# A change to a kernel

A Trainium2 kernel in raw Bass. Each change is traced through the code before it is run; then its result is given, and at the end why.

## The inputs

The reference program's inputs, by name, type and shape:

~~~text
x: float32 [4, 512, 256]
ctx_1024: float32 [4, 512, 256]
g_xattn: float32 [1]
g_ffn: float32 [1]
L0_xattn_Wq: float32 [256, 256]
L0_xattn_bq: float32 [256]
L0_xattn_Wk: float32 [256, 256]
L0_xattn_bk: float32 [256]
L0_xattn_Wv: float32 [256, 256]
L0_xattn_bv: float32 [256]
L0_xattn_Wo: float32 [256, 256]
L0_xattn_bo: float32 [256]
L0_ffn_w_router: float32 [256, 8]
L0_ffn_fc1_w: float32 [8, 256, 512]
L0_ffn_fc2_w: float32 [8, 256, 256]
L0_ffn_gate_w: float32 [256, 512]
L0_ffn_up_w: float32 [256, 512]
L0_ffn_down_w: float32 [512, 256]
~~~

## The kernel

This version passes the check below. Parts that the changes do not touch are left out, as marked.

~~~python
from contextlib import ExitStack
import concourse.bass as bass
from concourse import mybir
P = 128
ALU = mybir.AluOpType
ACT = mybir.ActivationFunctionType
AX = mybir.AxisListType
F32 = mybir.dt.float32
F32R = mybir.dt.float32r
U32 = mybir.dt.uint32
I32 = mybir.dt.int32
def flamingo_layer(nc, x, ctxT, g_xattn, g_ffn, WqT, bq, WkT, bk, WvT, bv, WoT, bo,
                   w_router, fc1_w, fc2_w, gate_w, up_w, down_w, out):
    B, S, D = x.shape
    H = 16
    DK = D // H
    T = B * S
    NT = T // P
    TB = S // P
    DC = D // P
# ... lines 21 to 25 left out
    G = 4
# ... lines 27 to 33 left out
    KS = TERMS * DK
    KM = KS + 2
    VW = 2 * DK
    VS = DK + 1
# ... lines 38 to 50 left out
    q_scr = nc.dram_tensor("q_parts", (B, 2, D, S), F32, kind="Internal").ap()
    k_scr = nc.dram_tensor("k_parts", (B, 2, D, S), F32, kind="Internal").ap()
    TURNED = GROUPS - 2
    r_scr = nc.dram_tensor("o_scales", (TURNED, G, S), F32, kind="Internal").ap()
# ... lines 55 to 60 left out
    with ExitStack() as stack:
        def sb(name, shape, dt=F32):
            return stack.enter_context(nc.sbuf_tensor(name, shape, dt))
        def sem(name):
            return stack.enter_context(nc.semaphore(name))
        def sems(name, n):
            return [sem(f"{name}{i}") for i in range(n)]
        ident = sb("ident", [P, P])
        before = sb("before", [P, P])
        ones = sb("ones", [P, P])
        W = {n: sb(f"w_{n}", [P, DC, D]) for n in "qkvo"}
# ... lines 72 to 86 left out
        CH = sb("CH", [P, NT, DT])
        ZERO = sb("ZERO", [P, DT])
        stats = sb("stats", [P, NT, 6])
        mv = sb("mv", [P, NT, 2])
        var_eps = sb("var_eps", [P, NT])
        rstd = sb("rstd", [P, NT])
        minus_half = sb("minus_half", [P, NT])
        with nc.sbuf_tensor("QK", [P, 8192], F32R) as QK:
            pass
        R1 = sb("R1", [P, 8192])
        R2 = sb("R2", [P, 8192])
        R3 = sb("R3", [P, 8192])
        R4 = sb("R4", [P, NT * VROW + 1024])
        PS = stack.enter_context(nc.psum_tensor("PS", [P, 8, 512], F32))
        fc1 = R3[:, :].rearrange("p (c e n) -> p c e n", c=DC, e=E)
        XN = R2[:, 0:2048].rearrange("p (s t d) -> p s t d", s=2, t=TB)
        XNT = R2[:, 2048:4096].rearrange("p (s c n) -> p s c n", s=2, c=DC)
        CT = R2[:, 4096:6144].rearrange("p (s c n) -> p s c n", s=2, c=DC)
        QP = R3[:, 4096:8192].rearrange("p (j a n) -> p j a n", j=4, a=2)
        QS = [QK[:, 1024 * g:1024 * (g + 1)].rearrange("p (h n) -> p h n", h=2) for g in range(NG)]
        KST = [QK[:, 4096 + 1024 * g:4096 + 1024 * (g + 1)].rearrange("p (h n) -> p h n", h=2) for g in range(NG)]
        PT = R2[:, :].rearrange("p (k h n) -> p k h n", k=TB, h=G)
        VA = R4[:, 0:NT * VROW].rearrange("p (t w) -> p t w", t=NT)
        PART = [R3[:, 2560 + 512 * n:2560 + 512 * (n + 1)] for n in range(TB - 1)]
        OT = [R4[:, NT * VROW + 512 * i:NT * VROW + 512 * (i + 1)] for i in range(2)]
        nmax = sb("nmax", [P, 2, G * TB])
        nmax_parts = sb("nmax_parts", [P, 2, 2, G * TB])
        mturned = sb("mturned", [P, 2, 2 * G * TB])
        mparts = sb("mparts", [2 * G * TB, 2, P])
# ... lines 116 to 122 stand in the diff
        H2T = R1[:, 0:4096].rearrange("p (c n) -> p c n", c=DC)
        SG = R2[:, 4096:5120].rearrange("p (s n) -> p s n", s=2)
        HS = R1[:, 4096:8192].rearrange("p (s c n) -> p s c n", s=2, c=IC)
        XG = R4[:, 3072:3072 + UN * DT].rearrange("p (s d) -> p s d", s=UN)
        XGT = R4[:, 768:1536].rearrange("p (s d) -> p s d", s=UN)
        HE = R4[:, 1536:2304].rearrange("p (s d) -> p s d", s=UN)
        HET = R4[:, 2304:3072].rearrange("p (s d) -> p s d", s=UN)
        SE = R2[:, 5120:5888].rearrange("p (s d) -> p s d", s=UN)
        YE = R2[:, 5888:6656].rearrange("p (s d) -> p s d", s=UN)
        FU1 = R2[:, 0:4096].rearrange("p (g c n) -> p g c n", g=UP, c=DC)
        FU2 = R1[:, 4096:6144].rearrange("p (g c n) -> p g c n", g=UP, c=IE // P)
        GA = R3[:, :].rearrange("p (t k d) -> p t k d", t=NT, k=2)
        LG = sb("LG", [P, NT, E])
        mx8 = sb("mx8", [P, NT, 8])
        ix8 = sb("ix8", [P, NT, 8], U32)
        ixf = sb("ixf", [P, NT, 2])
        io8 = sb("io8", [P, E])
        io16 = sb("io16", [P, NT])
        io40 = sb("io40", [P, WHOLE])
        unit_at = sb("unit_at", [P, MIXED])
        unit_io = sb("unit_io", [1, 2, UP * MIXED])
        io4 = sb("io4", [P, UP])
        ecap = sb("ecap", [P, E])
        OH = sb("OH", [P, NT, 2, E])
        OHS = sb("OHS", [P, NT, E])
        PRE = sb("PRE", [P, NT + 1, E])
        RK = sb("RK", [P, TB, E])
        PM = sb("PM", [P, NT, 2, E])
        posf = sb("posf", [P, NT, 2])
# ... lines 152 to 168 left out
        eid = sb("eid", [1, WHOLE], I32)
        row = sb("row", [1, WHOLE], I32)
        unit_eid = sb("unit_eid", [1, UP * MIXED], I32)
        unit_row = sb("unit_row", [1, UP * MIXED], I32)
        pad = sb("pad", [1, E], I32)
        sc = sb("sc", [P, 4, NT])
        scg = sb("scg", [P, 2, NT])
        w_in = {n: sem(f"w_in_{n}") for n in ("q", "k", "v", "o", "router", "shared", "fc1", "fc2", "bias", "small")}
        x_in = sems("x_in", B)
        ct_in = sems("ct_in", 2)
        const_ready, consts, units_io = sem("const_ready"), sem("consts"), sem("units_io")
        fu1_dve, fu1_act, fu2_dve, fu2_act = (sem(n) for n in ("fu1_dve", "fu1_act", "fu2_dve", "fu2_act"))
        scaled = sem("scaled")
        ln_stats, ln_mv, ln_ve, ln_rstd = sem("ln_stats"), sem("ln_mv"), sem("ln_ve"), sem("ln_rstd")
        xn_ready, xt_done, xnt_ready = sem("xn_ready"), sem("xt_done"), sem("xnt_ready")
        qk_done, v_done = sem("qk_done"), sem("v_done")
        wq_scaled = sem("wq_scaled")
        high_ready, low_ready, full_ready = sem("high_ready"), sem("low_ready"), sem("full_ready")
        qp_out = sems("qp_out", 4)
        va_ready = sem("va_ready")
        bv_ready, bvo_done, bo_scaled = sem("bv_ready"), sem("bvo_done"), sem("bo_scaled")
        va_ones = sem("va_ones")
        ld_group = sems("ld_group", NG)
        kones = sem("kones")
        smax_done, max_ready = sems("smax_done", 2), sem("max_ready")
        high_max, split_ready, turned_max, m_ready = sem("high_max"), sem("split_ready"), sem("turned_max"), sem("m_ready")
        m_in = sems("m_in", 2)
        summed = sem("summed")
        st_done, exp_done, pv_done, sums_out = sems("st_done", 2), sem("exp_done"), sem("pv_done"), sem("sums_out")
# ... lines 198 to 204 stand in the diff
        tg_bo_ready, x_biased = sem("tg_bo_ready"), sem("x_biased")
        h2_ready, h2_t, lg_done, lg_ready = (sem(n) for n in ("h2_ready", "h2_t", "lg_done", "lg_ready"))
        dve_route, chosen, ranked, placed = sem("dve_route"), sem("chosen"), sem("ranked"), sem("placed")
        counted, table_ready, gap_ready, exp_sc = sem("counted"), sem("table_ready"), sem("gap_ready"), sem("exp_sc")
        tokens_in, token_of, dest_ready, combined = (sem(n) for n in ("tokens_in", "token_of", "dest_ready", "combined"))
        zero_ready, zero_out, padded, scattered = sem("zero_ready"), sem("zero_out"), sem("padded"), sem("scattered")
        gu_done, silu_ready, hs_ready, down_done, base_ready = (sem(n) for n in ("gu_done", "silu_ready", "hs_ready", "down_done", "base_ready"))
        xg_in = sems("xg_in", UN)
        xg_t, xgt_ready, h1_done, se_ready, he_ready, he1 = (sem(n) for n in ("xg_t", "xgt_ready", "h1_done", "se_ready", "he_ready", "he1"))
        he_t, het_ready, y_done, y_ready = (sem(n) for n in ("he_t", "het_ready", "y_done", "y_ready"))
        y_out = sems("y_out", UN)
        ga_in = sems("ga_in", B)
        tile_ready, out_done = sem("tile_ready"), sem("out_done")
        block = stack.enter_context(nc.Block())
        def wait(eng, s, n):
            if not isinstance(n, int) or n > 0:
                eng.wait_ge(s, n)
        def mixed(j):
            return j in MIXED_AT
        def rows_in(j):
            return sum(16 * UP if mixed(i) else 16 for i in range(j % UN, j + 1, UN))
        def table_column(j):
            return WHOLE + MIXED_AT.index(j) if mixed(j) else WHOLE_AT.index(j)
        def units(m):
            return range(UP * m, UP * (m + 1))
        STEPS = GROUPS * TB
        EARLY = 7 * G
        EARLY_J = ((0, 0, 0, 0), (0, 0, 0, 0), (2, 2, 4, 4), (4, 4, 4, 4))
        def max_tile(n):
# ... lines 234 to 250 left out
        def ring_bank(*name):
            return (TURN_OF[name] + 2) % 4
# ... lines 253 to 287 left out
        def ctt(b, c):
            n = DC * b + c
            return CTX[:, n, :] if n < TURNED // 2 else CTT
        def times(i):
            return 16 * (i // 2 + 1)
        def pack_heads(queue, i, heads, done):
            for j in heads:
                at = G * DK * (i % 2) + DK * j
                queue.dma_start(CTX[at:at + DK, i // 2, :], OT[i % 2][P // G * j:P // G * j + DK, :]).then_inc(done[i % 2], 16)
        @block.sync
        def _(sp):
            sp.dma_start(CT[:, 0, :, :], ctxT[:, 0:S].rearrange("(c p) n -> p c n", p=P)).then_inc(ct_in[0], 16)
            sp.dma_start(W["k"][:, :, :], WkT.rearrange("(c p) n -> p c n", p=P)).then_inc(w_in["k"], 16)
            sp.dma_start(W["q"][:, :, :], WqT.rearrange("(c p) n -> p c n", p=P)).then_inc(w_in["q"], 16)
            sp.dma_start(CT[:, 1, :, :], ctxT[:, S:2 * S].rearrange("(c p) n -> p c n", p=P)).then_inc(ct_in[1], 16)
# ... lines 303 to 310 left out
            sp.dma_start(W["o"][:, :, :], WoT.rearrange("(c p) n -> p c n", p=P)).then_inc(w_in["o"], 16)
# ... lines 312 to 320 left out
            def load_group(i, pieces=range(UNIT)):
                b, g = divmod(i, NG)
                if i >= NG:
                    for r in range(2):
                        sp.wait_ge(st_done[r], G // 2 * TB * (i - NG + 1))
                else:
                    sp.wait_ge(kones, g + 1)
                rows = slice(g * G * DK, (g + 1) * G * DK)
                for piece in pieces:
                    t, r = divmod(piece, 2)
                    at = slice(HALF * r + t * DK, HALF * r + (t + 1) * DK)
                    sp.dma_start(QS[g][at, :, :].bitcast(F32),
                                 q_scr[b, Q_PART[t], rows, :].rearrange("(h r d) n -> r d h n", r=2, d=DK)[r])\
                      .then_inc(ld_group[g], 16)
                    sp.dma_start(KST[g][at, :, :].bitcast(F32),
                                 k_scr[b, K_PART[t], rows, :].rearrange("(h r d) n -> r d h n", r=2, d=DK)[r])\
                      .then_inc(ld_group[g], 16)
            def load_max(i):
                sp.wait_ge(m_ready, TB * (i + 1))
                for part in range(2):
                    sp.dma_start(QS[i % NG][KS + part:P:HALF, :, :].bitcast(F32).rearrange("p h n -> p (h n)"),
                                 mparts[G * TB * part:G * TB * (part + 1), i % 2, :]).then_inc(m_in[i % 2], 16)
            def load_sums(i):
                sp.wait_ge(summed, (TB - 1) * (i + 1))
                sp.dma_start(DENS[:, i % 2, :], OT[i % 2][DK:P:P // G, :].rearrange("j (q n) -> j q n", n=G * TB)).then_inc(den_in[i % 2], 16)
            def store_scale(i):
                sp.wait_ge(scale_ready, i + 1)
                sp.dma_start(r_scr[i].rearrange("j (q n) -> (j q) n", n=G * TB), SCALE[:, i % 2, :]).then_inc(scale_out[i % 2], 16)
            def load_scale(i):
# ... lines 350 to 358 stand in the diff
                    sp.dma_start(fc1[:, c, e, :], fc1_w[e, c * P:(c + 1) * P, :].rearrange("e p n -> p e n"))\
                      .then_inc(w_in["fc1"], 16)
                for c in range(IE // P):
                    sp.dma_start(fc2[:, c, e, :], fc2_w[e, c * P:(c + 1) * P, :].rearrange("e p n -> p e n"))\
                      .then_inc(w_in["fc2"], 16)
            EXPERTS_AT = {GROUPS - NG: (0,), GROUPS - 2: (1, 2)}
            store_parts(0)
            parts_stored(0)
            load_group(0)
            store_parts(1)
            load_group(1)
            store_parts(2)
            load_group(2, range(0, 4))
            load_max(0)
            load_group(2, range(4, UNIT))
            load_group(3)
            store_parts(3)
            for i in range(GROUPS):
                if i and (i + 3) % NG == 0 and i + 3 < GROUPS:
                    parts_stored((i + 3) // NG)
                if 0 < i and i + 3 < GROUPS:
                    load_group(i + 3, (0, 1))
                    sp.wait_ge(exp_done, G * (TB * i + 1))
                    load_group(i + 3, range(2, UNIT))
                if i + 1 < GROUPS:
                    load_max(i + 1)
                if 0 <= i - 1 < TURNED:
                    load_sums(i - 1)
                if 0 <= i - 2 < TURNED:
# ... lines 388 to 399 left out
                if i == GROUPS - 1:
                    sp.wait_ge(zero_ready, 3)
                    sp.dma_start(slot_x[E * CAP:ROWS, :].rearrange("(n p) d -> p n d", p=P),
                                 ZERO[:, :].unsqueeze(1).to_broadcast([P, SPARE, DT])).then_inc(zero_out, 16)
# ... lines 404 to 448 left out
            for b in range(B):
                sp.dma_start(GA[:, b * TB:(b + 1) * TB, :, :].rearrange("p t k d -> p t (k d)"),
                             token_y[2 * b * S:2 * (b + 1) * S, :].rearrange("(t p k) d -> p t (k d)", p=P, k=2))\
# ... lines 452 to 462 left out
        def _(pool):
# ... lines 464 to 507 left out
                nc.gpsimd.tensor_tensor(nmax_parts[:, i % 2, 1, :], nmax[:, i % 2, :], nmax_parts[:, i % 2, 0, :],
                                        ALU.subtract).then_inc(split_ready, 1)
            def max_rows(i):
                pool.wait_ge(turned_max, i + 1)
                if i >= 2:
                    pool.wait_ge(summed, (TB - 1) * (i - 1))
                    pool.wait_ge(m_in[i % 2], 32 * (i // 2))
                for k in range(TB):
                    at = slice(32 * k, 32 * (k + 1))
                    nc.gpsimd.tensor_copy(mparts[:, i % 2, at], mturned[at, i % 2, :]).then_inc(m_ready, 1)
                pool.wait_ge(m_ready, TB * (i + 1))
            pool.wait_ge(kones, NG)
            pool.wait_ge(w_in["small"], 64)
            for c in range(DC):
                nc.gpsimd.tensor_scalar(bv_wide[:, c, :], ones[:, :], bv_col[:, c:c + 1], None, ALU.mult).then_inc(bv_ready, 1)
            pool.wait_ge(bv_ready, DC)
            pool.wait_ge(scaled, 3)
            nc.gpsimd.tensor_scalar(tg_bo[:, :], bo_row[:, :], tg[:, 0:1], None, ALU.mult).then_inc(bo_scaled, 1)
            pool.wait_ge(bo_scaled, 1)
            def rest_of_parts(b, j):
                pool.wait_ge(full_ready, 4 * (b - 2) + j + 1)
                pool.wait_ge(low_ready, 4 * b + j)
                nc.gpsimd.tensor_tensor(QP[:, j, 1, :], QP[:, j, 1, :], QP[:, j, 0, :], ALU.subtract).then_inc(low_ready, 1)
            def rstd_second(b):
                pool.wait_ge(ln_ve, B + b + 1)
                sl = slice(b * TB, (b + 1) * TB)
                nc.gpsimd.tensor_tensor(rstd[:, sl], var_eps[:, sl], minus_half[:, sl], ALU.pow).then_inc(ln_rstd, 1)
                pool.wait_ge(wo_done, 2 * (b + 1))
                nc.gpsimd.iota(CH[:, sl, D], [[2 * P, TB]], base=2 * P * TB * b, channel_multiplier=2,
                               allow_small_or_imprecise_dtypes=True).then_inc(tokens_in, 1)
# ... lines 538 to 545 stand in the diff
                for t in (b * TB + n for n in tiles):
                    for k in range(2):
                        nc.gpsimd.indirect_dma_start(slot_x, bass.IndirectOffsetOnAxis(ap=pos[:, t, k:k + 1], axis=0),
                                                     CH[:, t, :], None).then_inc(scattered, 16)
            nc.gpsimd.memset(taken[:, E:E + 1], 0.0).then_inc(units_io, 1)
            nc.gpsimd.iota(io4[:, :], [[UR, UP]], base=0, channel_multiplier=0,
                           allow_small_or_imprecise_dtypes=True).then_inc(units_io, 1)
            for g in range(UP):
                pool.wait_ge(units_io, 2 + g)
                nc.gpsimd.iota(unit_at[UR * g:UR * (g + 1), :], [[UP, MIXED]], base=g, channel_multiplier=0,
                               allow_small_or_imprecise_dtypes=True).then_inc(units_io, 1)
            pool.wait_ge(units_io, 2 + UP)
            nc.gpsimd.iota(unit_io[:, 0, :], [[1, UP * MIXED]], base=0, channel_multiplier=0,
                           allow_small_or_imprecise_dtypes=True).then_inc(units_io, 1)
            nc.gpsimd.iota(unit_io[:, 1, :], [[UR, UP * MIXED]], base=0, channel_multiplier=0,
                           allow_small_or_imprecise_dtypes=True).then_inc(units_io, 1)
            pool.wait_ge(units_io, 4 + UP)
            for b in (2, 3):
                for j in range(4):
                    if b == 3 and j == 1:
                        split_max(0)
                        pool.wait_ge(low_ready, 4 * b + j)
                        max_rows(0)
                    rest_of_parts(b, j)
            pool.wait_ge(xn_ready, NT)
            pool.wait_ge(tg_bo_ready, 1)
            def bias_x(tiles):
                for t in tiles:
                    nc.gpsimd.tensor_tensor(X[:, t, :], X[:, t, :], tg_bo[:, :], ALU.add).then_inc(x_biased, 1)
            def pack_out(i):
                pool.wait_ge(summed, (TB - 1) * (i + 1))
                pack_heads(pool, i, (0, 1, 2, 3), ctx_in)
            def add_part(i, kt):
                pool.wait_ge(sums_out, TB * i + kt + 1)
                pool.wait_ge(summed, (TB - 1) * i + kt - 1)
                nc.gpsimd.tensor_tensor(OT[i % 2], OT[i % 2], PART[kt - 1], ALU.add).then_inc(summed, 1)
            for i in range(TURNED + 1):
                if i:
                    add_part(i - 1, 3)
                split_max(i + 1)
                max_rows(i + 1)
                if i:
# ... lines 588 to 598 stand in the diff
            scale_context(TURNED // 2 - 2)
            add_part(TURNED, 2)
            add_part(TURNED, 3)
            rstd_second(1)
            scale_context(TURNED // 2 - 1)
            add_part(TURNED + 1, 1)
            add_part(TURNED + 1, 2)
            add_part(TURNED + 1, 3)
            scatter(0, (0,))
            rstd_second(2)
            scatter(0, (1, 2, 3))
            scatter(1, (0, 1))
            rstd_second(3)
            scatter(1, (2, 3))
            for b in range(2, B):
                scatter(b)
            for j in range(SLOTS):
                pool.wait_ge(dest_ready, j + 1)
                pool.wait_ge(y_ready, j + 1)
                nc.gpsimd.indirect_dma_start(token_y, bass.IndirectOffsetOnAxis(ap=dest[:, j:j + 1], axis=0),
                                             YE[:, j % UN, :], None).then_inc(y_out[j % UN], 16)
        @block.scalar
        def _(act):
            act.dma_start(W["v"][:, :, :], WvT.rearrange("(c p) n -> p c n", p=P)).then_inc(w_in["v"], 16)
            act.dma_start(X[:, 0:TB, :], x[0].rearrange("(t p) d -> p t d", p=P)).then_inc(x_in[0], 16)
            for t_, src in ((bias_qk[:, 0, :], bq), (bias_qk[:, 1, :], bk)):
                act.dma_start(t_, src).then_inc(w_in["bias"], 16)
            def v_copy(b, at_bank, h):
                act.wait_ge(v_done, 2 * b + h + 1)
                at = slice(b * TB + 2 * h, b * TB + 2 * h + 2)
                nc.scalar.copy(VA[:, at, 0:H * VS].rearrange("p t (h w) -> p t h w", w=VS)[:, :, :, 0:DK],
                               at_bank.rearrange("p (t h w) -> p t h w", t=2, w=DK)).then_inc(va_ready, 1)
            act.wait_ge(va_ones, 1)
            v_copy(0, PS[:, v_bank(0, 0), :], 0)
            v_copy(0, PS[:, v_bank(0, 1), :], 1)
# ... lines 634 to 638 left out
            for c in range(DC):
                nc.scalar.activation(W["q"][:, c, :], W["q"][:, c, :], ACT.Copy, scale=0.25).then_inc(wq_scaled, 1)
            def xnt_copy(b):
                if b >= 2:
                    act.wait_ge(qk_done, 4 * (b - 1))
# ... lines 644 to 648 left out
            def first_part(b, j):
                act.wait_ge(qk_done, 4 * b + j + 1)
# ... lines 651 to 657 left out
            def load_context(b):
                act.wait_ge(v_done, 2 * (b - 1))
                act.dma_start(CT[:, b % 2, :, :], ctxT[:, b * S:(b + 1) * S].rearrange("(c p) n -> p c n", p=P)).then_inc(ct_in[b % 2], 16)
            for b in range(B):
                if b == 2:
                    for h in range(2):
                        v_copy(b, PS[:, v_bank(b, h), :], h)
                    act.wait_ge(w_in["small"], 64)
                    nc.scalar.activation(tg[:, :], gates[:, :], ACT.Tanh).then_inc(scaled, 1)
                first_part(b, 0)
                first_part(b, 1)
                if b + 2 < B:
                    load_context(b + 2)
                if b == 0:
                    xnt_copy(0)
                    v_copy(1, PS[:, v_bank(1, 0), :], 0)
                if 0 < b < B - 1:
                    xnt_copy(b + 1)
                first_part(b, 2)
                first_part(b, 3)
                if b == 0:
                    xnt_copy(1)
                if b == 0:
                    v_copy(1, PS[:, v_bank(1, 1), :], 1)
            def sums_copy(n):
                i, kt = divmod(n, TB)
                act.wait_ge(pv_done, n + 1)
                if kt == 0 and 2 <= i < TURNED + 2:
                    act.wait_ge(ctx_in[i % 2], G * times(i - 2))
                    act.wait_ge(den_in[i % 2], times(i - 2))
                if kt and i:
                    act.wait_ge(summed, (TB - 1) * (i - 1) + kt)
                nc.scalar.copy(PART[kt - 1] if kt else OT[i % 2], PS[:, ring_bank("sums", n), :]).then_inc(sums_out, 1)
            def h2t_first(b):
                act.wait_ge(h2_t, 2 * b + 1)
                nc.scalar.copy(H2T[:, 0, b * S:(b + 1) * S], PS[:, bank("h2_t", b, 0), :]).then_inc(h2t_ready[0], 1)
# ... lines 694 to 699 stand in the diff
                        if i == 0 and kt == 2 and j == 2:
                            act.wait_ge(v_done, 2 * B)
                        nc.scalar.activation(PT[:, kt, j, :], PS[:, ring_bank("score", TB * i + kt, j), :], ACT.Exp).then_inc(exp_done, 1)
# ... lines 703 to 710 stand in the diff
            def silu(b, c):
                n = IC * b + c
                act.wait_ge(gu_done, n + 1)
                if n >= 2:
                    act.wait_ge(hs_ready, n - 1)
                nc.scalar.activation(SG[:, n % 2, :], PS[:, gu_bank(n, 0), :], ACT.Silu).then_inc(silu_ready, 1)
            silu(0, 0)
            silu(0, 1)
            h2t_first(2)
            silu(0, 2)
            silu(0, 3)
            h2t_first(3)
            for b in range(1, BE):
                for c in range(IC):
                    silu(b, c)
                if b == 1:
                    act.wait_ge(gap_ready, 1)
                    nc.scalar.activation(sc[:, 1, :], sc[:, 0, :], ACT.Exp).then_inc(exp_sc, 1)
            act.wait_ge(xg_t, 1)
            nc.scalar.copy(XGT[:, 0, :], PS[:, 0, 0:D]).then_inc(xgt_ready, 1)
            def hidden_copy(j, u):
                act.wait_ge(he_t, j + 1)
                nc.scalar.copy(HET[:, u, :], PS[:, 4, 0:IE]).then_inc(het_ready, 1)
            fu_act = [act.alloc_register(f"fu_act_{g}") for g in (2, 3)]
            def unit_expert(register):
                return bass.ds(act.snap(register, min_val=0, max_val=E - 1), 1)
            def unit_first(m, c):
                act.wait_ge(h1_done, MIXED_AT[m] - UN + 1)
                if c == 0:
# ... lines 740 to 749 left out
            for j in range(SLOTS):
                u = j % UN
                act.wait_ge(h1_done, j + 1)
                wait(act, he_ready, j - UN + 1)
# ... lines 754 to 770 left out
        def _(dve):
# ... lines 772 to 780 left out
            def normalise(b, n0, dst, ready):
                dve.wait_ge(ln_rstd, n0 + b + 1)
                for t in range(TB):
                    tt = b * TB + t
                    nc.vector.tensor_scalar(dst(t), X[:, tt, :], mv[:, tt, 0:1], rstd[:, tt:tt + 1],
                                            ALU.subtract, ALU.mult).then_inc(ready, 1)
# ... lines 787 to 835 left out
            def scale_of(i):
# ... lines 837 to 839 left out
                nc.vector.reciprocal(SCALE[:, i % 2, :], DENS[:, i % 2, :]).then_inc(scale_ready, 1)
            def denominators(i):
# ... lines 842 to 845 left out
                nc.vector.reciprocal(rden[:, i % 2, :, :], o[:, :, :, DK]).then_inc(rden_ready, 1)
            def head_out(i):
                dve.wait_ge(rden_ready, i - TURNED + 1)
                o = PS[:, 7, :].rearrange("p (q h w) -> p q h w", q=TB, h=G)
                nc.vector.tensor_tensor(
                    LAST[:, :, (i - TURNED) * G * DK:(i - TURNED + 1) * G * DK].rearrange("p q (h w) -> p q h w", h=G),
                    o[:, :, :, 0:DK], rden[:, i % 2, :, :].unsqueeze(3).to_broadcast([P, TB, G, DK]),
                    ALU.mult).then_inc(ctx_ready, 1)
            def bias_row():
                dve.wait_ge(bo_scaled, 1)
                dve.wait_ge(bvo_done, 1)
                nc.vector.scalar_tensor_tensor(out=tg_bo[:, :], in0=PS[:, 3, 0:D], scalar=tg[:, 0:1], in1=tg_bo[:, :],
                                               op0=ALU.mult, op1=ALU.add).then_inc(tg_bo_ready, 1)
# ... lines 859 to 861 left out
            def residual(b, halves=(0, 1)):
                dve.wait_ge(x_biased, TB * (b + 1))
                for h in halves:
                    dve.wait_ge(wo_done, 2 * b + h + 1)
                    tt = slice(b * TB + 2 * h, b * TB + 2 * h + 2)
                    nc.vector.scalar_tensor_tensor(out=X[:, tt, :], in0=PS[:, bank("wo", b, h), :].rearrange("p (t d) -> p t d", t=2),
                                                   scalar=tg[:, 0:1], in1=X[:, tt, :], op0=ALU.mult, op1=ALU.add)\
# ... lines 869 to 872 left out
            def h2t_second(b):
# ... lines 874 to 876 left out
                nc.vector.tensor_copy(H2T[:, 1, b * S:(b + 1) * S], PS[:, bank("h2_t", b, 1), :]).then_inc(h2t_ready[1], 1)
# ... lines 878 to 887 left out
            def hidden(b, c):
# ... lines 889 to 892 left out
                nc.vector.tensor_tensor(HS[:, b % 2, c, :], SG[:, n % 2, :], PS[:, gu_bank(n, 1), :], ALU.mult)\
                    .then_inc(hs_ready, 1)
            def shared_out(b, h):
                dve.wait_ge(down_done, 2 * b + h + 1)
                tt = slice(b * TB + 2 * h, b * TB + 2 * h + 2)
                nc.vector.scalar_tensor_tensor(out=X[:, tt, :], in0=PS[:, 6 + h, :].rearrange("p (t d) -> p t d", t=2),
                                               scalar=tg[:, 1:2], in1=X[:, tt, :], op0=ALU.mult, op1=ALU.add)\
                    .then_inc(base_ready, 1)
            def shared_tile(t):
                dve.wait_ge(down_done, 2 * (B - 1) + t + 1)
                nc.vector.scalar_tensor_tensor(out=X[:, NT - TB + t, :], in0=PS[:, down_bank(B - 1, t), 0:D],
                                               scalar=tg[:, 1:2], in1=X[:, NT - TB + t, :], op0=ALU.mult, op1=ALU.add)\
# ... lines 905 to 915 left out
            def choose(b):
# ... lines 917 to 923 left out
                step(nc.vector.tensor_tensor(OH[:, sl, :, :], io8[:, :].unsqueeze(1).unsqueeze(1).to_broadcast([P, TB, 2, E]),
                                             ixf[:, sl, :].unsqueeze(3).to_broadcast([P, TB, 2, E]), ALU.is_equal))
# ... lines 926 to 933 left out
            def place(b):
                sl = slice(b * TB, (b + 1) * TB)
                dve.wait_ge(ranked, b + 1)
                step(nc.vector.tensor_tensor(RK[:, :, :], PS[:, bank("rank", b), 0:TB * E].rearrange("p (t e) -> p t e", t=TB),
                                             ecap[:, :].unsqueeze(1).to_broadcast([P, TB, E]), ALU.add))
                step(nc.vector.tensor_tensor(PM[:, sl, :, :], OH[:, sl, :, :],
                                             RK[:, :, :].unsqueeze(2).to_broadcast([P, TB, 2, E]), ALU.mult))
# ... lines 941 to 943 left out
            def tabulate():
                dve.wait_ge(counted, 1)
                total = PS[:, bank("count", 0), 0:E]
                step(nc.vector.tensor_tensor(cnt_gt[:, :, :], total.unsqueeze(2).to_broadcast([P, E, NT]),
                                             io16[:, :].unsqueeze(1).to_broadcast([P, E, NT]), ALU.is_ge))
                nc.vector.tensor_tensor(pad[:, :], PS[0:1, bank("count", 0), 0:E], ecap[0:1, :], ALU.add).then_inc(table_ready, 1)
                step(nc.vector.tensor_reduce(tl[:, 0, :], cnt_gt[:, :, :], AX.X, ALU.add))
                many([nc.vector.scalar_tensor_tensor(out=rest_of[:, :], in0=tl[:, 0, :], scalar=-float(P), in1=total,
                                                     op0=ALU.mult, op1=ALU.add),
                      nc.vector.tensor_scalar(hop[:, 0, :], tl[0:1, 0, :], -float(P), float(CAP), ALU.mult, ALU.add)])
                summed(tl)
                step(nc.vector.tensor_tensor(ge[:, 0, 0:WHOLE, :], io40[:, :].unsqueeze(2).to_broadcast([P, WHOLE, E]),
                                             tl[:, 3, :].unsqueeze(1).to_broadcast([P, WHOLE, E]), ALU.is_ge))
                many([nc.vector.tensor_tensor(ge[0:1, 1, 0:WHOLE, :], ge[0:1, 0, 0:WHOLE, :],
                                              hop[:, 0, :].unsqueeze(1).to_broadcast([1, WHOLE, E]), ALU.mult),
                      nc.vector.tensor_reduce(eidf[:, 0:WHOLE], ge[:, 0, 0:WHOLE, :], AX.X, ALU.add)])
                step(nc.vector.tensor_reduce(rowf[:, 0:WHOLE], ge[0:1, 1, 0:WHOLE, :], AX.X, ALU.add))
                nc.vector.scalar_tensor_tensor(out=row[:, :], in0=io40[0:1, :], scalar=float(P), in1=rowf[:, 0:WHOLE],
                                               op0=ALU.mult, op1=ALU.add).then_inc(table_ready, 1)
# ... lines 963 to 967 left out
            def tabulate_units():
                dve.wait_ge(units_io, 4 + UP)
                dve.wait_ge(table_ready, 3)
                many([nc.vector.tensor_tensor(rest_gt[:, :, :], rest_of[:, :].unsqueeze(2).to_broadcast([P, E, UP]),
                                              io4[:, :].unsqueeze(1).to_broadcast([P, E, UP]), ALU.is_gt),
                      nc.vector.tensor_scalar(capped[:, :], tl[:, 3, :], float(WHOLE), float(P), ALU.min, ALU.mult)])
# ... lines 974 to 976 left out
                step(nc.vector.scalar_tensor_tensor(out=un[:, 2, :], in0=tl[:, 0, :], scalar=float(UP), in1=un[:, 1, :],
                                                    op0=ALU.mult, op1=ALU.add))
                step(nc.vector.scalar_tensor_tensor(out=un[:, 0, :], in0=taken[:, 0:E], scalar=-1.0 / UR, in1=un[:, 2, :],
                                                    op0=ALU.mult, op1=ALU.add))
                many([nc.vector.tensor_scalar(hop[:, 1, :], un[0:1, 0, :], -float(UR), float(CAP), ALU.mult, ALU.add),
# ... lines 982 to 984 left out
                many([nc.vector.tensor_tensor(gem[:, :, :], unit_at[:, :].unsqueeze(2).to_broadcast([P, MIXED, E]),
                                              un[:, 3, :].unsqueeze(1).to_broadcast([P, MIXED, E]), ALU.is_ge),
                      nc.vector.tensor_tensor(ge[0:1, 0, :, :], unit_io[:, 0, :].unsqueeze(2).to_broadcast([1, UP * MIXED, E]),
                                              un[0:1, 3, :].unsqueeze(1).to_broadcast([1, UP * MIXED, E]), ALU.is_ge)])
                many([nc.vector.tensor_reduce(eidf[:, WHOLE:SLOTS], gem[:, :, :], AX.X, ALU.add),
                      nc.vector.tensor_reduce(ueidf[:, :], ge[0:1, 0, :, :], AX.X, ALU.add),
                      nc.vector.tensor_tensor(ge[0:1, 1, :, :], ge[0:1, 0, :, :],
                                              hop[:, 0, :].unsqueeze(1).to_broadcast([1, UP * MIXED, E]), ALU.mult)])
# ... lines 993 to 1079 left out
            def scales():
# ... lines 1081 to 1083 left out
                step(nc.vector.tensor_tensor(sc[:, 0, :], sc[:, 1, :], sc[:, 3, :], ALU.mult))
                step(nc.vector.tensor_scalar(scg[:, 0, :], sc[:, 3, :], tg[:, 1:2], None, ALU.mult))
                step(nc.vector.tensor_scalar(scg[:, 1, :], sc[:, 0, :], tg[:, 1:2], None, ALU.mult))
            def slot_result(j):
                u = j % UN
                dve.wait_ge(y_done, j + 1)
                wait(dve, y_out[u], j // UN * 16)
# ... lines 1091 to 1116 left out
            for j in range(SLOTS):
                it, u = divmod(j, UN)
                dve.wait_ge(se_ready, j + 1)
                wait(dve, he_t, j - UN + 1)
                nc.vector.tensor_tensor(HE[:, u, :], SE[:, u, :], PS[:, 1 + u, IE:I2], ALU.mult).then_inc(he_ready, 1)
# ... lines 1122 to 1137 left out
            def combine(t):
                dve.wait_ge(ga_in[t // TB], 16)
                dve.wait_ge(base_ready, 2 * min(t // TB + 1, B - 1))
                nc.vector.scalar_tensor_tensor(out=X[:, t, :], in0=GA[:, t, 0, :], scalar=scg[:, 0, t:t + 1],
                                               in1=X[:, t, :], op0=ALU.mult, op1=ALU.add).then_inc(combined, 1)
                dve.wait_ge(combined, t + 1)
                nc.vector.scalar_tensor_tensor(out=X[:, t, :], in0=GA[:, t, 1, :], scalar=scg[:, 1, t:t + 1],
                                               in1=X[:, t, :], op0=ALU.mult, op1=ALU.add).then_inc(tile_ready, 1)
# ... lines 1146 to 1160 left out
        def _(pe):
# ... lines 1162 to 1175 left out
            def scores_for_max(n):
# ... lines 1177 to 1189 left out
                wait(pe, max_ready, max_user(n))
# ... lines 1191 to 1206 left out
            def value_rows(b, h, tiles=(0, 1)):
# ... lines 1208 to 1213 left out
                for t in (2 * h + n for n in tiles):
                    for c in range(DC):
                        last = mm(PS[:, v_bank(b, h), (t % 2) * D:(t % 2 + 1) * D], CT[:, b % 2, c, t * P:(t + 1) * P],
                                  W["v"][:, c, :], start=(c == 0), stop=(c == DC - 1))
                    if t % 2:
                        last.then_inc(v_done, 1)
            def chunk(b, j):
# ... lines 1221 to 1233 left out
                w, src = (W["k"], CT) if j < 2 else (W["q"], XNT)
# ... lines 1235 to 1237 left out
                last.then_inc(qk_done, 1)
                early_scores(EARLY_J[b][j])
            def bias_product():
# ... lines 1241 to 1243 left out
                for c in range(DC):
                    last = mm(PS[:, 3, 0:D], bv_wide[:, c, :], W["o"][:, c, :], start=(c == 0), stop=(c == DC - 1))
# ... lines 1246 to 1269 left out
            def last_value_rows(h, n):
                if n == 0:
                    turn_free("v", h)
                if n == 0 and h == 0:
                    pe.wait_ge(full_ready, 7)
                t = 2 * h + n
                for c in range(DC):
                    last = mm(PS[:, ring_bank("v", h), n * D:(n + 1) * D], CT[:, (B - 1) % 2, c, t * P:(t + 1) * P],
                              W["v"][:, c, :], start=(c == 0), stop=(c == DC - 1))
                if n:
                    last.then_inc(v_done, 1)
            def values(i, kt):
# ... lines 1282 to 1289 left out
                for j in range(G):
                    last = mm(PS[32 * j:32 * j + VW, ring_bank("sums", n), :], VA[:, b * TB + kt, (g * G + j) * VS:(g * G + j) * VS + VW], PT[:, kt, j, :],
                              start=True, stop=True, tile_position=(0, 32 * j))
                last.then_inc(pv_done, 1)
            def out_transpose(i):
                pe.wait_ge(summed, (TB - 1) * (i + 1))
                pe.wait_ge(max_ready, maxima(G * TB * GROUPS))
                wait(pe, ctx_ready, i - TURNED)
# ... lines 1298 to 1322 left out
            def out_projection(b, halves=(0, 1)):
                pe.wait_ge(w_in["o"], 16)
                pe.wait_ge(ctx_scaled, min(DC * (b + 1), TURNED // 2))
                if b == B - 1:
                    pe.wait_ge(ctt_ready[1], 1)
                for h in halves:
                    bank_free("wo", b, h)
                    for t in range(2):
                        for c in range(DC):
                            last = mm(PS[:, bank("wo", b, h), t * D:(t + 1) * D],
                                      ctt(b, c)[:, (2 * h + t) * P:(2 * h + t + 1) * P],
                                      W["o"][:, c, :], start=(c == 0), stop=(c == DC - 1))
# ... lines 1335 to 1343 left out
            def router(b):
# ... lines 1345 to 1348 left out
                for t in range(TB):
                    for c in range(DC):
                        last = mm(PS[32 * t:32 * (t + 1), bank("router", b), 0:P], wr[:, c, :],
                                  H2T[:, c, b * S + t * P:b * S + (t + 1) * P],
# ... lines 1353 to 1371 left out
                    h2_transpose(0)
                if n == 3:
                    out_projection(2, (0,))
                    router(0)
                if n == 4:
                    router_rows(0)
                    out_projection(2, (1,))
                    h2_transpose(1)
                if n == 5:
                    rank(0)
                    router(1)
            pe.wait_ge(consts, 9)
            for i in range(GROUPS):
                b, g = divmod(i, NG)
                pe.wait_ge(m_in[i % 2], 32 * (i // 2 + 1))
                if i < NG:
                    pe.wait_ge(kones, g + 1)
                def scores(kt, j):
                    n = G * (TB * i + kt) + j
                    if n == 1:
                        pe.wait_ge(tg_bo_ready, 1)
                    if n == 2:
                        pe.wait_ge(full_ready, 8)
                    turn_free("score", TB * i + kt, j)
                    h, r = divmod(j, 2)
                    at = slice(HALF * r, HALF * r + KM)
                    mm(PS[:, ring_bank("score", TB * i + kt, j), :], KST[g][at, h, kt * P:(kt + 1) * P], QS[g][at, h, :],
                       start=True, stop=True).then_inc(st_done[r], 1)
                for kt in range(TB):
# ... lines 1401 to 1411 stand in the diff
                        scores_for_max(n + 1)
                    if i == 0 and kt < 2:
                        last_value_rows(kt, 1)
                    scores(kt, 3)
                    if kt:
                        values(i, kt - 1)
                    elif i:
                        values(i - 1, TB - 1)
                    if kt == 1 and i > TURNED:
                        out_transpose(i - 1)
                    tail(TB * i + kt - TAIL)
            values(GROUPS - 1, TB - 1)
            def gate_or_up(b, c, k):
                n = IC * b + c
                if k == 0:
                    if n == 0:
                        pe.wait_ge(w_in["shared"], 48)
                        pe.wait_ge(exp_done, G * TB * GROUPS)
                    if n == 1:
                        pe.wait_ge(sums_out, STEPS)
                    if c == 0:
                        for d in range(DC):
                            pe.wait_ge(h2t_ready[d], b + 1)
                    if n >= 2:
                        pe.wait_ge(hs_ready, n - 1)
                w = (wgate, wup)[k]
                for d in range(DC):
                    last = mm(PS[:, gu_bank(n, k), :], w[:, d, c * P:(c + 1) * P], H2T[:, d, b * S:(b + 1) * S],
                              start=(d == 0), stop=(d == DC - 1))
# ... lines 1441 to 1507 left out
            def transpose_rows(j):
                u = j % UN
                pe.wait_ge(xg_in[u], rows_in(j))
                wait(pe, xgt_ready, j)
# ... lines 1512 to 1514 left out
            def transpose_hidden(j):
                u = j % UN
                pe.wait_ge(he_ready, j + 1)
                wait(pe, het_ready, j)
# ... lines 1519 to 1521 left out
            def first_product(j):
                u = j % UN
                pe.wait_ge(xgt_ready, j + 1)
                wait(pe, he_ready, j - UN + 1)
# ... lines 1526 to 1539 left out
            def second_product(j):
                u = j % UN
                pe.wait_ge(het_ready, j + 1)
                wait(pe, y_ready, j - UN + 1)
# ... lines 1544 to 1595 left out
def kernel(**inputs):
# ... lines 1597 to 1600 left out
    B, S, D = a['x'].shape
    laid = [
        a['x'],
        a['ctx_1024'].reshape(B * S, D).T,
# ... lines 1605 to 1616 left out
    args.append(nc.dram_tensor("out_dram", (B, S, D), F32, kind="ExternalOutput").ap())
# ... lines 1618 to 1620 left out
~~~

## The check

Each version is built for the chip and then run in the instruction-level simulator with its race detector on. The run must end, and the outputs must be finite and agree with the reference within bounds. A version can fail by a data race, a semaphore race, a deadlock, NaN or inf, wrong values, a read of memory that it has not written, or a refusal by the build. The simulator fills memory that was never written with NaN and refuses most reads of bytes that still belong to an earlier tile.

## Change 1, to the kernel above

~~~diff
--- before.py
+++ after.py
@@ -116,7 +116,7 @@
         rden = sb("rden", [P, 2, TB, G])
         DENS = sb("DENS", [P, 2, G * TB])
         SCALE = sb("SCALE", [P, 2, G * TB])
-        SCALES = W["v"][:, :, :].rearrange("p c d -> p (c d)")
+        SCALES = [W[n][:, :, :].rearrange("p c d -> p (c d)") for n in "vq"]
         CTX = CH[:, :, :].rearrange("p t d -> p (t d)")[:, 24:24 + TURNED // 2 * S].rearrange("p (n s) -> p n s", s=S)
         LAST = W["k"][:, :, :].rearrange("p c d -> p (c d)").rearrange("p (q w) -> p q w", q=TB)
         CTT = R4[:, 0:512]
@@ -198,7 +198,7 @@
         ot_t, rden_ready, ctx_ready = sem("ot_t"), sem("rden_ready"), sem("ctx_ready")
         ctx_in = sems("ctx_in", 2)
         den_in, scale_out = sems("den_in", 2), sems("scale_out", 2)
-        scale_ready, scale_in, ctx_scaled = sem("scale_ready"), sems("scale_in", 2), sem("ctx_scaled")
+        scale_ready, scale_in, ctx_scaled = sem("scale_ready"), sems("scale_in", 4), sem("ctx_scaled")
         ct_t, wo_done, x1_ready = (sem(n) for n in ("ct_t", "wo_done", "x1_ready"))
         ctt_ready, h2t_ready = sems("ctt_ready", DC), sems("h2t_ready", DC)
         wr_zero, lt_done, lt_ready = sem("wr_zero"), sem("lt_done"), sem("lt_ready")
@@ -350,9 +350,11 @@
                 sp.wait_ge(scale_out[i % 2], times(i))
                 if i == 0:
                     sp.wait_ge(v_done, 2 * B)
-                wait(sp, ctx_scaled, i // 2)
-                sp.dma_start(SCALES[64 * (i % 2):64 * (i % 2 + 1), :],
-                             r_scr[i].unsqueeze(1).to_broadcast([G, DK, S])).then_inc(scale_in[i % 2], 16)
+                if i == 2:
+                    sp.wait_ge(qk_done, 4 * B)
+                wait(sp, ctx_scaled, i // 2 - 1)
+                sp.dma_start(SCALES[i // 2 % 2][64 * (i % 2):64 * (i % 2 + 1), :],
+                             r_scr[i].unsqueeze(1).to_broadcast([G, DK, S])).then_inc(scale_in[i % 4], 16)
             def load_expert(e):
                 e = slice(e, e + 1)
                 for c in range(DC):
@@ -538,8 +540,8 @@
             def scale_context(n):
                 for h in range(2):
                     pool.wait_ge(ctx_in[h], 16 * G * (n + 1))
-                    pool.wait_ge(scale_in[h], 16 * (n + 1))
-                nc.gpsimd.tensor_tensor(CTX[:, n, :], CTX[:, n, :], SCALES, ALU.mult).then_inc(ctx_scaled, 1)
+                    pool.wait_ge(scale_in[2 * (n % 2) + h], 16 * (n // 2 + 1))
+                nc.gpsimd.tensor_tensor(CTX[:, n, :], CTX[:, n, :], SCALES[n % 2], ALU.mult).then_inc(ctx_scaled, 1)
             def scatter(b, tiles=(0, 1, 2, 3)):
                 pool.wait_ge(tokens_in, 2 + b)
                 pool.wait_ge(placed, b + 1)
@@ -588,11 +590,11 @@
                     pack_out(i - 1)
                 else:
                     bias_x(range(4))
+                if i >= 5 and i % 2:
+                    scale_context((i - 5) // 2)
                 if i < 12:
                     bias_x(range(4 + i, 5 + i))
                 add_part(i, 1)
-                if i >= 5 and i % 2:
-                    scale_context((i - 5) // 2)
                 if i < TURNED:
                     add_part(i, 2)
             rstd_second(0)
@@ -694,6 +696,8 @@
             for i in range(GROUPS):
                 for kt in range(TB):
                     for j in range(G):
+                        if i == 0 and kt < 2 and j == 3:
+                            v_copy(B - 1, PS[:, ring_bank("v", kt), :], kt)
                         act.wait_ge(st_done[j % 2], G // 2 * (TB * i + kt) + j // 2 + 1)
                         if i:
                             act.wait_ge(pv_done, TB * (i - 1) + kt + 1)
@@ -703,8 +707,6 @@
                         n = TB * i + kt - TAIL
                         if j == 3 and n in (2, 4):
                             h2t_first(n // 2 - 1)
-                    if i == 0 and kt < 2:
-                        v_copy(B - 1, PS[:, ring_bank("v", kt), :], kt)
                     if TB * i + kt:
                         sums_copy(TB * i + kt - 1)
             sums_copy(STEPS - 1)
@@ -1401,11 +1403,11 @@
                     pairs = pairs_at(i, kt)
                     scores(kt, 0)
                     scores(kt, 1)
+                    if i == 0 and kt < 2:
+                        last_value_rows(kt, 0)
                     for n in pairs[0:1]:
                         scores_for_max(n)
                         scores_for_max(n + 1)
-                    if i == 0 and kt < 2:
-                        last_value_rows(kt, 0)
                     scores(kt, 2)
                     for n in pairs[1:2]:
                         scores_for_max(n)
~~~

### Trace

1. Hunks in order.
- `SCALES` becomes a list of two [P, 512] views, over `W["v"]` and `W["q"]`.
- `scale_in` grows from 2 to 4 semaphores.
- `load_scale` gains `qk_done >= 4 * B` at i == 2, its `ctx_scaled` wait drops from i // 2 to i // 2 - 1, and the target and semaphore are re-indexed.
- `scale_context` is re-indexed to match.
- In the pool loop `scale_context((i - 5) // 2)` moves ahead of `bias_x` and `add_part(i, 1)`.
- In scalar, `v_copy(B - 1, ...)` moves from after the j == 3 exp to before it, for i == 0, kt < 2.
- In tensor, `last_value_rows(kt, 0)` moves ahead of the first pair of `scores_for_max`.

2. Shapes. `PT` gives TB = 4 and S = 512. `GROUPS` is 16, `TURNED` is 14, and `CTX` has 7 planes. The old `SCALES` met a 512-wide `CTX[:, n, :]`, so DC * D = 512 and `W["q"]` has the same size. SBUF does not grow. The printed semaphores come to roughly 140 with the two new ones, below the 256 on the core, of which some are reserved.

3. Does each wait meet the right DMA? Load i = 2n + h goes to `scale_in[i % 4]`, and the reader uses 2 * (n % 2) + h. n=0 reads 0 and 1 at 16; n=1 reads 2 and 3 at 16; n=2 reads 0 and 1 at 32 (loads 4 and 5); n=6 reads 0 and 1 at 64 (loads 12 and 13, the fourth on each). Buffer i // 2 % 2 equals n % 2. Indices agree.

4. Can two DMAs in flight share one semaphore, which the Trainium skill's DMA page warns makes partial increments ambiguous? Loads i and i + 4 share. Load 4 first waits `ctx_scaled >= 1`, and `scale_context(0)` increments it only after its waits on loads 0 and 1 at 16. Load 13 waits for 5, so `scale_context(4)`, the consumer of loads 8 and 9, is complete. No mixed increments.

5. Is a scale buffer overwritten while it is read? Load 4 writes buffer 0, last read by n=0, and waits for 1. Load 6 writes buffer 1, last read by n=1, and waits for 2. Load 12 writes buffer 0, last read by n=4, and waits for 5. Loads 0 to 3 get no such wait and have no previous scale reader. The lowered threshold is exact for two buffers.

6. Who still uses `W["q"]` when load 2 overwrites it? The scalar engine scales it in place, and `chunk` reads it for j >= 2, with `last.then_inc(qk_done, 1)`. There are 4 chunks per batch, so `qk_done >= 16` covers the last product. Load 3 follows on the same sequencer behind that wait. `LAST` uses `W["k"]`, `bias_product` uses `W["o"]`, and the late value rows use `W["v"]`, covered by `v_done >= 2 * B` at i == 0. An alias of `W["q"]` in lines 72 to 86 is unseen; the printed lines have no further reader.

7. Can the earlier `scale_context` close a cycle? At pool i=5 it needs scales 0 and 1; at i=13, scales 8 and 9. Generally the newest is group i - 4. `pack_out(i - 1)` stands before it, and so do `add_part(i - 1, 3)` and `max_rows(i + 1)`. In sync, scale i - 4 belongs near step i - 2; the exact place is in lines 388 to 399, left out. Suppose it were as late as step i. `load_max(i + 1)` needs `m_ready` from `max_rows(i + 1)`, already done. `load_sums(i - 1)` needs `summed` 3i, already done. `exp_done` at group i, kt 0 sits behind `sums_copy(4i - 2)`, whose kt is 2 in group i - 1, needing 3(i - 2) + 2. None requires `add_part(i, 1)`. The `ctx_scaled` wait for load i - 4 = 2n + 1 is n - 1, supplied by `scale_context(n - 2)`. No cycle in the printed waits.

8. Does the moved scale operation conflict with its neighbours? `bias_x` touches X and `tg_bo`; `add_part` touches `OT` and `PART`; the scale operation touches `CTX` and `SCALES`. `ctx_in` still guards the packed rows. n=0..4 run in the loop, then 5 and 6 follow, so the increments still total 7 and `out_projection` gets its minimum of 7.

9. Does the moved `v_copy` deadlock? The tensor order at kt=0 is score 0, score 1, value half 0, maxima, score 2, maxima, value half 1 with `v_done` to 7, score 3. Scalar runs exp 0, 1, 2, then waits `v_done >= 7`, copies, then exp 3. The value product is issued before score 3 and needs neither exp 3 nor its own copy. At kt=1 the count is 8, likewise ahead of score 3. The later `v_done >= 2 * B` wait at kt=2 is already met.

10. Can a ring bank be reused too soon? Score and value allocations keep their relative order; only the maxima move around them. `turn_free` is left out, but the copy now finishes earlier than before, so a waiter on `va_ready` is only helped. A wait on an exp count standing for the copy would be stronger than before.

11. Does value half 0 ahead of the maxima block? It waits `full_ready >= 7`. `scores(0, 2)` needs 8 anyway. A cycle would need the seventh full part queued behind a maximum from loop step 0. `EARLY` is 28, and `EARLY_J` sums to 12 + 16 = 28, so the early maxima are issued inside `chunk`, before this loop. The vector order itself is left out; nothing printed ties part 7 to a step-0 maximum.

12. Does the split value bank lose sums? Each half closes its own `start`/`stop` group before the next opens; per the Trainium skill's PSUM page `first_mm` clears bits, not data. The first half survives until the copy.

13. Weighing: the riskiest new access is the load-2 write into `W["q"]`, closed by `sp.wait_ge(qk_done, 4 * B)`. Remaining doubt lies in the unseen ring helpers and vector order. The forecast is a pass.

Verdict before the run: it passes the check (chance of passing: 87 in 100).

### Result

The version passed the check. It also gave the right result on a Trainium2 chip.

## Why change 1 passed

A near version failed with a semaphore race:

~~~text
SemaphoreRace: SP (I-297) increments semaphore 176:scale_in0 from 16 to 32 and is not ordered after Pool (I-1466)'s wait for it >= 16, which can be met by SP (I-236) (incremented it to 16) and also by this update: on hardware the wait may pass after either.
~~~

From that version to this one:

~~~diff
--- before.py
+++ after.py
@@ -199,5 +199,5 @@
         ctx_in = sems("ctx_in", 2)
         den_in, scale_out = sems("den_in", 2), sems("scale_out", 2)
-        scale_ready, scale_in, ctx_scaled = sem("scale_ready"), sems("scale_in", 2), sem("ctx_scaled")
+        scale_ready, scale_in, ctx_scaled = sem("scale_ready"), sems("scale_in", 4), sem("ctx_scaled")
         ct_t, wo_done, x1_ready = (sem(n) for n in ("ct_t", "wo_done", "x1_ready"))
         ctt_ready, h2t_ready = sems("ctt_ready", DC), sems("h2t_ready", DC)
@@ -355,5 +355,5 @@
                 wait(sp, ctx_scaled, i // 2 - 1)
                 sp.dma_start(SCALES[i // 2 % 2][64 * (i % 2):64 * (i % 2 + 1), :],
-                             r_scr[i].unsqueeze(1).to_broadcast([G, DK, S])).then_inc(scale_in[i % 2], 16)
+                             r_scr[i].unsqueeze(1).to_broadcast([G, DK, S])).then_inc(scale_in[i % 4], 16)
             def load_expert(e):
                 e = slice(e, e + 1)
@@ -541,5 +541,5 @@
                 for h in range(2):
                     pool.wait_ge(ctx_in[h], 16 * G * (n + 1))
-                    pool.wait_ge(scale_in[h], 16 * (n + 1))
+                    pool.wait_ge(scale_in[2 * (n % 2) + h], 16 * (n // 2 + 1))
                 nc.gpsimd.tensor_tensor(CTX[:, n, :], CTX[:, n, :], SCALES[n % 2], ALU.mult).then_inc(ctx_scaled, 1)
             def scatter(b, tiles=(0, 1, 2, 3)):
@@ -697,4 +697,6 @@
                 for kt in range(TB):
                     for j in range(G):
+                        if i == 0 and kt < 2 and j == 3:
+                            v_copy(B - 1, PS[:, ring_bank("v", kt), :], kt)
                         act.wait_ge(st_done[j % 2], G // 2 * (TB * i + kt) + j // 2 + 1)
                         if i:
@@ -702,6 +704,4 @@
                         if i == 0 and kt == 2 and j == 2:
                             act.wait_ge(v_done, 2 * B)
-                        if i == 0 and kt < 2 and j == 3:
-                            v_copy(B - 1, PS[:, ring_bank("v", kt), :], kt)
                         nc.scalar.activation(PT[:, kt, j, :], PS[:, ring_bank("score", TB * i + kt, j), :], ACT.Exp).then_inc(exp_done, 1)
                         n = TB * i + kt - TAIL
~~~

The easiest break was completion counting. Dropping the wait from `i // 2` to `i // 2 - 1` lets load 2 be issued before `scale_context(0)` has passed its waits. With `scale_in[i % 2]`, load 2 raised the same semaphore as load 0. The message shows exactly this: SP takes `scale_in0` from 16 to 32, unordered after Pool's wait for 16.

Here `scale_in[i % 4]` sends loads 0 and 2 to different semaphores. The diff also moves the `v_copy` lines in front of the `st_done` wait; they neither raise nor await `scale_in`, so they are not what the message names. The next load on `scale_in[0]` is load 4. It first passes `wait(sp, ctx_scaled, i // 2 - 1)` with 1, and `scale_context(0)` gives that increment only after its waits for 16. The reader's `scale_in[2 * (n % 2) + h]` at `16 * (n // 2 + 1)` matches: n=6 wants 64, and loads 0, 4, 8 and 12 supply it on semaphore 0.

The old kernel was protected by the stricter wait: load 2 needed `ctx_scaled` 1. The deciding rule is behind the message: an increment that a wait does not count must be ordered after that wait or after the increments that the wait counts, and load 2's was ordered after neither. The Trainium skill's DMA page supports it on hardware: two DMAs in flight on one semaphore can mix partial counts, so each in-flight slot needs its own.

The buffers follow the same distance of two: load 4 rewrites `SCALES[0]` after n=0 has read it. The first write into `W["q"]` is behind `sp.wait_ge(qk_done, 4 * B)`.

The trace in hindsight. The forecast was right. Step 4 decided it, with step 3 confirming that writer and reader indices agree; together they close precisely the race that the near version met.

The recounts hold: 140 semaphores with UN = 3, n=6 at 64, load 13 waiting for 5, scale operations n=0..4 inside the loop, and 28 early maxima.

Steps 6, 7, 9, 10 and 11 leaned partly on left-out lines: other views of `W["q"]`, the place of `load_scale` in the sync loop, `turn_free`, and the vector order. The pass settles these for the simulator, and the stated chip run gave the right result. The near version on a chip: not run.

To carry over. When a change lets DMA loads run one buffer further ahead, check that the next load on each completion semaphore is ordered after the consumer's wait for the previous one or after the previous one's completion, as well as that the data buffer is free.
